# Two-DMA weight and mask chunk loads with an (r, g) partition layout, earlier x reloads, and bias staged in the output ring

A Trainium2 kernel in raw Bass, reviewed for correctness before it was run.

## The reference

~~~python
import numpy as np
import jax
import jax.numpy as jnp
def _softmax(x, axis=-1):
    return jax.nn.softmax(x, axis=axis)
def _gelu(x):
    return jax.nn.gelu(x, approximate=True)
def _silu(x):
    return jax.nn.silu(x)
def _sigmoid(x):
    return jax.nn.sigmoid(x)
def _layernorm(x, axis=-1, eps=1e-05):
    m = jnp.mean(x, axis=axis, keepdims=True)
    v = jnp.var(x, axis=axis, keepdims=True)
    return (x - m) / jnp.sqrt(v + eps)
def _scatter_add(tgt, idx, src, axis=0):
    return tgt.at[idx].add(src)
def _segment_sum(src, seg, n):
    return jax.ops.segment_sum(src, seg, n)
kernel_name = 'mk_cond_resid_d1_seqx_r4_7cbe75'
def setup_inputs(seed: int=0):
    np.random.seed(seed)
    _w = jnp.asarray
    def _rec_inputs():
        import jax
        import jax.numpy as jnp
        _rk = jax.random.key(seed)
        x = 7.22e-05 + 1 * jax.random.normal(jax.random.fold_in(_rk, 1), (32, 256, 256), jnp.float32)
        _lenS = 256 - jax.random.randint(jax.random.fold_in(_rk, 7), (32,), 0, max(1, 256 // 4) + 1, jnp.int32)
        _lenS2 = 256 - jax.random.randint(jax.random.fold_in(_rk, 8), (32,), 0, max(1, 256 // 4) + 1, jnp.int32)
        cond_8 = jax.random.uniform(jax.random.fold_in(_rk, 11), (32, 8), jnp.float32, 0.0, 0.999837)
        return (x, cond_8)
    x, cond_8 = _rec_inputs()
    def _L0_cond_setup():
        import jax, jax.numpy as jnp
        import numpy as np
        key = jax.random.key(seed)
        k1, k2, k3, k4, k5 = jax.random.split(key, 5)
        B, N, T, O, G = (32, 64, 256, 256, 8)
        x = jax.random.normal(k1, (B, N, T), dtype=jnp.float32)
        y = jax.random.uniform(k2, (B, G), dtype=jnp.float32)
        weight = jax.random.normal(k3, (G, O, T), dtype=jnp.float32) * (1.0 / np.sqrt(T))
        mask = jax.random.uniform(k4, (O, T), dtype=jnp.float32)
        bias = jax.random.normal(k5, (O,), dtype=jnp.float32)
        return {'x': x, 'y': y, 'weight': weight, 'mask': mask, 'bias': bias}
    _L0_cond_all = _L0_cond_setup()
    _L0_cond_in = {k: v for k, v in _L0_cond_all.items() if k in ('weight', 'mask', 'bias')}
    del _L0_cond_all
    return {'x': x, 'cond_8': cond_8, 'L0_cond_weight': _L0_cond_in['weight'], 'L0_cond_mask': _L0_cond_in['mask'], 'L0_cond_bias': _L0_cond_in['bias']}
def reference(x, cond_8, L0_cond_weight, L0_cond_mask, L0_cond_bias):
    import jax
    import jax.numpy as jnp
    def _L0_cond_ref(x, y, weight, mask, bias):
        import jax, jax.numpy as jnp
        import numpy as np
        masked_w = weight * mask[None, :, :]
        w_bot = jnp.einsum('bg,got->bot', y, masked_w)
        return jnp.einsum('bnt,bot->bno', x, w_bot) + bias
    x = x + _L0_cond_ref(x, cond_8, L0_cond_weight, L0_cond_mask, L0_cond_bias)
    return x
_drawn_inputs = setup_inputs
def setup_inputs(seed=0):
    import zlib
    import numpy as np
    out = dict(_drawn_inputs(seed))
    spreads = {}
    factors = {}
    for name, (base, spread) in spreads.items():
        noise = np.random.default_rng([zlib.crc32(name.encode()), seed]).standard_normal(out[name].shape)
        drawn = base * np.exp(spread * noise) if base else spread * noise
        out[name] = jnp.asarray(drawn.astype(out[name].dtype))
    for name, factor in factors.items():
        out[name] = (out[name] * factor).astype(out[name].dtype)
    return out
~~~

## The kernel before

This version passed the check below.

~~~python
from contextlib import ExitStack
import concourse.bass as bass
from concourse import mybir
P = 128
F32 = mybir.dt.float32
F32R = mybir.dt.float32r
ALU = mybir.AluOpType
ACT = mybir.ActivationFunctionType
AX_X = mybir.AxisListType.X
BANK = 512
XS = 4
CH = 2
def conditional_residual(nc, x, cond, weight, mask, bias, out):
    B, N, T = x.shape
    G, O, _ = weight.shape
    R = P // G
    Q = O // R
    KC = T // P
    J = N // P
    PAIRS = B // 2
    CHUNKS = Q // CH
    GEN = CHUNKS * KC
    LOADS = 16 * (1 + G) * (CHUNKS // XS)
    PAIR = 2 * J * T
    assert O == N == T and B * R == BANK and CH * BANK == PAIR == KC * BANK and J * O == BANK
    assert PAIRS % XS == 0 and CHUNKS % XS == 0
    x_dram = x.rearrange("(i b) (p j) t -> i p b (j t)", b=2, j=J)
    out_dram = out.rearrange("(i b) (p j) o -> i p b (j o)", b=2, j=J)
    weight_dram = weight.rearrange("g (r q) t -> (g r) (q t)", q=Q)
    mask_dram = mask.rearrange("(r q) t -> r (q t)", q=Q)
    with ExitStack() as ctx:
        def sb(name, shape, dt=F32):
            return ctx.enter_context(nc.sbuf_tensor(name, shape, dt))
        def psum(name, shape):
            return ctx.enter_context(nc.psum_tensor(name, shape, F32))
        def sem(name):
            return ctx.enter_context(nc.semaphore(name))
        w_hi = sb("w_hi", [P, KC, B, Q, R], F32R)
        w_lo = sb("w_lo", [P, KC, B, Q, R], F32R)
        mw_hi = sb("mw_hi", [P, 2, CH, T], F32R)
        mw_lo = sb("mw_lo", [P, 2, CH, T], F32R)
        y_hi = sb("y_hi", [P, B, R], F32R)
        y_lo = sb("y_lo", [P, B, R], F32R)
        x_ring = sb("x_ring", [P, XS, PAIR])
        out_ring = sb("out_ring", [P, XS, PAIR])
        xt_hi = sb("xt_hi", [P, XS, KC, 2, J, P], F32R)
        xt_lo = sb("xt_lo", [P, XS, KC, 2, J, P], F32R)
        bias_rows = sb("bias_rows", [P, O])
        ident = sb("ident", [P, P])
        cond_rows = sb("cond_rows", [B, G])
        cond_wide = sb("cond_wide", [B, G, R])
        diag = sb("diag", [P, R])
        yt_hi = sb("yt_hi", [P, B], F32R)
        yt_lo = sb("yt_lo", [P, B])
        transposes = psum("transposes", [P, 2, PAIR])
        products = psum("products", [P, 2, PAIR])
        cond_loaded = sem("cond_loaded")
        bias_loaded = sem("bias_loaded")
        ident_zeroed = sem("ident_zeroed")
        ident_ready = sem("ident_ready")
        cond_widened = sem("cond_widened")
        yt_ready = sem("yt_ready")
        yt_hi_ready = sem("yt_hi_ready")
        y_parts_ready = sem("y_parts_ready")
        y_ready = sem("y_ready")
        slot_moved = [sem(f"slot_moved{s}") for s in range(XS)]
        masked = sem("masked")
        mw_hi_ready = sem("mw_hi_ready")
        mw_lo_ready = sem("mw_lo_ready")
        x_loaded = [sem(f"x_loaded{s}") for s in range(XS)]
        transposed = sem("transposed")
        xt_hi_ready = sem("xt_hi_ready")
        xt_lo_ready = sem("xt_lo_ready")
        x_biased = sem("x_biased")
        products_ready = sem("products_ready")
        w_hi_ready = sem("w_hi_ready")
        evacuated = sem("evacuated")
        block = ctx.enter_context(nc.Block())
        def stage(slot):
            whole = out_ring[:, slot, :].rearrange("p (w f) -> p w f", w=2)
            return whole[:, 0, :], whole[:, 1, :]
        @block.sync
        def _(sp):
            def load_chunk(c):
                raw, masks = stage(c % XS)
                if c >= XS:
                    sp.wait_ge(mw_lo_ready, c - XS + 1)
                cols = slice(c * CH * T, (c + 1) * CH * T)
                sp.dma_start(raw, weight_dram[:, cols]).then_inc(slot_moved[c % XS], 16)
                for g in range(G):
                    sp.dma_start(masks[g * R:(g + 1) * R, :], mask_dram[:, cols]).then_inc(slot_moved[c % XS], 16)
            def load_pair(i, slot):
                sp.dma_start(x_ring[:, slot, :].rearrange("p (b f) -> p b f", b=2),
                             x_dram[i]).then_inc(x_loaded[slot], 16)
            sp.dma_start(cond_rows[:], cond).then_inc(cond_loaded, 16)
            load_chunk(0)
            load_chunk(1)
            load_pair(0, 0)
            load_chunk(2)
            load_pair(1, 1)
            sp.dma_start(bias_rows[:], bias.rearrange("(a o) -> a o", a=1).broadcast_to([P, O])).then_inc(bias_loaded, 16)
            load_chunk(3)
            for c in range(XS, CHUNKS):
                load_chunk(c)
            load_pair(2, 2)
            load_pair(3, 3)
            def finish_pair(r, s, more):
                i = r * XS + s
                sp.wait_ge(evacuated, GEN + i + 1)
                sp.dma_start(out_dram[i], out_ring[:, s, :].rearrange("p (b f) -> p b f", b=2)).then_inc(slot_moved[s], 16)
                if more:
                    load_pair(i + XS, s)
            with sp.Fori(0, PAIRS // XS - 1) as r:
                for s in range(XS):
                    finish_pair(r, s, True)
            for s in range(XS):
                finish_pair(PAIRS // XS - 1, s, False)
            for s in range(XS):
                sp.wait_ge(slot_moved[s], LOADS + 16 * (PAIRS // XS))
        @block.gpsimd
        def _(pool):
            nc.gpsimd.memset(ident[:], 0.0).then_inc(ident_zeroed, 1)
            pool.wait_ge(ident_zeroed, 1)
            nc.gpsimd.affine_select(out=ident[:], in_=ident[:], compare_op=ALU.not_equal, fill=1.0, base=0,
                                    pattern=[[-1, P]], channel_multiplier=1).then_inc(ident_ready, 1)
            def mask_chunk(c):
                raw, masks = stage(c % XS)
                pool.wait_ge(slot_moved[c % XS], 16 * (1 + G) * (c // XS + 1))
                nc.gpsimd.tensor_tensor(raw, raw, masks, ALU.mult).then_inc(masked, 1)
            def low_chunk(c):
                raw, _ = stage(c % XS)
                pool.wait_ge(mw_hi_ready, c + 1)
                if c >= 2:
                    pool.wait_ge(products_ready, KC * (c - 1))
                nc.gpsimd.tensor_tensor(mw_lo[:, c % 2].rearrange("p q t -> p (q t)"), raw,
                                        mw_hi[:, c % 2].rearrange("p q t -> p (q t)").bitcast(F32),
                                        ALU.subtract).then_inc(mw_lo_ready, 1)
            mask_chunk(0)
            for c in range(CHUNKS):
                if c + 1 < CHUNKS:
                    mask_chunk(c + 1)
                low_chunk(c)
            pool.wait_ge(bias_loaded, 16)
            def add_bias(r, s):
                pool.wait_ge(transposed, r * XS + s + 1)
                rows = x_ring[:, s, :].rearrange("p (a o) -> p a o", o=O)
                nc.gpsimd.tensor_tensor(rows, rows, bias_rows[:].unsqueeze(1).broadcast_to([P, 2 * J, O]),
                                        ALU.add).then_inc(x_biased, 1)
            with pool.Fori(0, PAIRS // XS) as r:
                for s in range(XS):
                    add_bias(r, s)
        @block.tensor
        def _(pe):
            def transpose_pair(i, s, landed):
                pe.wait_ge(x_loaded[s % XS], landed)
                if not isinstance(i, int) or i >= 2:
                    pe.wait_ge(xt_lo_ready, i - 1)
                for k in range(KC):
                    for b in range(2):
                        for j in range(J):
                            src = x_ring[:, s % XS, :].rearrange("p (b j t) -> p b j t", b=2, j=J)
                            dst = transposes[:, s % 2, :].rearrange("p (k b j n) -> p k b j n", k=KC, b=2, j=J)
                            last = nc.tensor.transpose(dst[:, k, b, j, :], src[:, b, j, k * P:(k + 1) * P], ident[:])
                last.then_inc(transposed, 1)
            def weigh_chunk(c):
                pe.wait_ge(mw_hi_ready, c + 1)
                pe.wait_ge(mw_lo_ready, c + 1)
                for k in range(KC):
                    if c >= 1:
                        pe.wait_ge(evacuated, KC * (c - 1) + k + 1)
                    for q in range(CH):
                        high = mw_hi[:, c % 2, q, k * P:(k + 1) * P]
                        low = mw_lo[:, c % 2, q, k * P:(k + 1) * P]
                        dst = products[:, k, q * BANK:(q + 1) * BANK]
                        ym, yl = (y[:].rearrange("p b r -> p (b r)") for y in (y_hi, y_lo))
                        nc.tensor.matmul(dst, high, ym, start=True, stop=False)
                        nc.tensor.matmul(dst, high, yl, start=False, stop=False)
                        last = nc.tensor.matmul(dst, low, ym, start=False, stop=True)
                    last.then_inc(products_ready, 1)
            def multiply_pair(i, s):
                pe.wait_ge(xt_lo_ready, i + 1)
                pe.wait_ge(evacuated, GEN + i - 1)
                for b in range(2):
                    for j in range(J):
                        dst = products[:, s % 2, (b * J + j) * O:(b * J + j + 1) * O]
                        for k in range(KC):
                            high, low = xt_hi[:, s, k, b, j, :], xt_lo[:, s, k, b, j, :]
                            wh, wl = (w[:, k, 2 * i + b].rearrange("p q r -> p (q r)") for w in (w_hi, w_lo))
                            nc.tensor.matmul(dst, high, wh, start=(k == 0), stop=False)
                            nc.tensor.matmul(dst, high, wl, start=False, stop=False)
                            last = nc.tensor.matmul(dst, low, wh, start=False, stop=(k == KC - 1))
                last.then_inc(products_ready, 1)
            pe.wait_ge(ident_ready, 1)
            pe.wait_ge(cond_widened, 1)
            nc.tensor.transpose(transposes[:, 1, 0:B], cond_wide[:].rearrange("b g r -> b (g r)"),
                                ident[0:B, 0:B]).then_inc(yt_ready, 1)
            pe.wait_ge(y_ready, 2)
            weigh_chunk(0)
            weigh_chunk(1)
            transpose_pair(0, 0, 16)
            weigh_chunk(2)
            transpose_pair(1, 1, 16)
            for c in range(3, CHUNKS):
                weigh_chunk(c)
            pe.wait_ge(evacuated, GEN)
            with pe.Fori(0, PAIRS // XS - 1) as r:
                for s in range(XS):
                    i = r * XS + s
                    transpose_pair(i + 2, s + 2, 16 * (r + (s + 2) // XS + 1))
                    multiply_pair(i, s)
            r = PAIRS // XS - 1
            for s in range(XS):
                i = r * XS + s
                if i + 2 < PAIRS:
                    transpose_pair(i + 2, s + 2, 16 * (r + 1))
                multiply_pair(i, s)
        @block.scalar
        def _(act):
            act.wait_ge(yt_ready, 1)
            nc.scalar.copy(yt_hi[:], transposes[:, 1, 0:B]).then_inc(yt_hi_ready, 1)
            def high_chunk(c):
                raw, _ = stage(c % XS)
                act.wait_ge(masked, c + 1)
                if c >= 2:
                    act.wait_ge(products_ready, KC * (c - 1))
                nc.scalar.copy(mw_hi[:, c % 2].rearrange("p q t -> p (q t)"), raw).then_inc(mw_hi_ready, 1)
            def high_weights(c):
                for k in range(KC):
                    act.wait_ge(products_ready, KC * c + k + 1)
                    nc.scalar.copy(w_hi[:, k, :, CH * c:CH * (c + 1), :].rearrange("p b q r -> p q b r"),
                                   products[:, k, :].rearrange("p (q b r) -> p q b r", q=CH, r=R)
                                   ).then_inc(w_hi_ready, 1)
            def high_pair(i, s):
                act.wait_ge(transposed, i + 1)
                if not isinstance(i, int) or i >= XS:
                    act.wait_ge(products_ready, GEN + i - XS + 1)
                nc.scalar.copy(xt_hi[:, s % XS].rearrange("p k b j n -> p (k b j n)"),
                               transposes[:, s % 2, :]).then_inc(xt_hi_ready, 1)
            high_chunk(0)
            high_chunk(1)
            for c in range(CHUNKS):
                high_weights(c)
                if c + 2 < CHUNKS:
                    high_chunk(c + 2)
                if c in (1, 2):
                    high_pair(c - 1, c - 1)
            with act.Fori(0, PAIRS // XS - 1) as r:
                for s in range(XS):
                    high_pair(r * XS + s + 2, s + 2)
            r = PAIRS // XS - 1
            for s in range(XS - 2):
                high_pair(r * XS + s + 2, s + 2)
        @block.vector
        def _(dve):
            dve.wait_ge(cond_loaded, 16)
            nc.vector.tensor_copy(cond_wide[:], cond_rows[:].unsqueeze(2).broadcast_to([B, G, R])).then_inc(cond_widened, 1)
            dve.wait_ge(ident_ready, 1)
            nc.vector.tensor_reduce(diag[:], ident[:].rearrange("p (g r) -> p r g", r=R), axis=AX_X,
                                    op=ALU.add).then_inc(y_parts_ready, 1)
            dve.wait_ge(yt_hi_ready, 1)
            nc.vector.tensor_tensor(yt_lo[:], transposes[:, 1, 0:B], yt_hi[:].bitcast(F32),
                                    ALU.subtract).then_inc(y_parts_ready, 1)
            dve.wait_ge(y_parts_ready, 2)
            for y, yt in ((y_hi, yt_hi[:].bitcast(F32)), (y_lo, yt_lo[:])):
                nc.vector.tensor_tensor(y[:], yt.unsqueeze(2).broadcast_to([P, B, R]),
                                        diag[:].unsqueeze(1).broadcast_to([P, B, R]), ALU.mult).then_inc(y_ready, 1)
            def low_weights(c):
                for k in range(KC):
                    dve.wait_ge(w_hi_ready, KC * c + k + 1)
                    high, low = (w[:, k, :, CH * c:CH * (c + 1), :].rearrange("p b q r -> p q b r") for w in (w_hi, w_lo))
                    nc.vector.tensor_tensor(low, products[:, k, :].rearrange("p (q b r) -> p q b r", q=CH, r=R),
                                            high.bitcast(F32), ALU.subtract).then_inc(evacuated, 1)
            def low_pair(i, s):
                dve.wait_ge(xt_hi_ready, i + 1)
                high, low = (xt[:, s % XS].rearrange("p k b j n -> p (k b j n)") for xt in (xt_hi, xt_lo))
                nc.vector.tensor_tensor(low, transposes[:, s % 2, :], high.bitcast(F32),
                                        ALU.subtract).then_inc(xt_lo_ready, 1)
            def finish_pair(r, s):
                i = r * XS + s
                dve.wait_ge(products_ready, GEN + i + 1)
                dve.wait_ge(x_biased, i + 1)
                dve.wait_ge(slot_moved[s], LOADS + 16 * r)
                split = {"a": 2 * J, "r": R}
                nc.vector.tensor_tensor(
                    out_ring[:, s, :].rearrange("p (a r q) -> p a r q", **split),
                    products[:, s % 2, :].rearrange("p (a q r) -> p a r q", **split),
                    x_ring[:, s, :].rearrange("p (a r q) -> p a r q", **split), ALU.add).then_inc(evacuated, 1)
            for c in range(CHUNKS):
                low_weights(c)
                if c in (1, 2):
                    low_pair(c - 1, c - 1)
            with dve.Fori(0, PAIRS // XS - 1) as r:
                for s in range(XS):
                    low_pair(r * XS + s + 2, s + 2)
                    finish_pair(r, s)
            r = PAIRS // XS - 1
            for s in range(XS):
                if s + 2 < XS:
                    low_pair(r * XS + s + 2, s + 2)
                finish_pair(r, s)
_INS = ["x", "cond_8", "L0_cond_weight", "L0_cond_mask", "L0_cond_bias"]
def kernel(**inputs):
    import numpy as np
    import concourse.bacc as bacc
    from concourse.bass_utils import run_bass_kernel_spmd
    nc = bacc.Bacc("TRN2", target_bir_lowering=False, num_devices=1)
    arrays, args = {}, []
    for name in _INS:
        a = np.ascontiguousarray(inputs[name])
        arrays[f"in_{name}"] = a
        args.append(nc.dram_tensor(f"in_{name}", a.shape, mybir.dt.from_np(a.dtype), kind="ExternalInput").ap())
    shape = inputs["x"].shape
    out = nc.dram_tensor("out", shape, F32, kind="ExternalOutput").ap()
    conditional_residual(nc, *args, out)
    result = run_bass_kernel_spmd(nc, [arrays], core_ids=[0])
    return result.results[0]["out"]
~~~

## The change

Each weight chunk now arrives with two DMAs instead of nine: the weight is read as `r g (q t)`, and the mask is read once with a zero-step broadcast over `g`. The condition rows and the selector `diag` are rebuilt for the same `(r g)` partition order. GpSimd writes x plus bias into `out_ring`, where VectorE adds the product in place. An x slot is therefore free once it is biased, and the next pair can load before the current one is stored. The first two x pairs also load and transpose one chunk earlier.

~~~diff
--- before.py
+++ after.py
@@ -19,15 +19,15 @@
     J = N // P
     PAIRS = B // 2
     CHUNKS = Q // CH
     GEN = CHUNKS * KC
-    LOADS = 16 * (1 + G) * (CHUNKS // XS)
+    LOADS = 16 * 2 * (CHUNKS // XS)
     PAIR = 2 * J * T
     assert O == N == T and B * R == BANK and CH * BANK == PAIR == KC * BANK and J * O == BANK
     assert PAIRS % XS == 0 and CHUNKS % XS == 0
     x_dram = x.rearrange("(i b) (p j) t -> i p b (j t)", b=2, j=J)
     out_dram = out.rearrange("(i b) (p j) o -> i p b (j o)", b=2, j=J)
-    weight_dram = weight.rearrange("g (r q) t -> (g r) (q t)", q=Q)
+    weight_dram = weight.rearrange("g (r q) t -> r g (q t)", q=Q)
     mask_dram = mask.rearrange("(r q) t -> r (q t)", q=Q)
     with ExitStack() as ctx:
         def sb(name, shape, dt=F32):
             return ctx.enter_context(nc.sbuf_tensor(name, shape, dt))
@@ -47,9 +47,9 @@
         xt_lo = sb("xt_lo", [P, XS, KC, 2, J, P], F32R)
         bias_rows = sb("bias_rows", [P, O])
         ident = sb("ident", [P, P])
         cond_rows = sb("cond_rows", [B, G])
-        cond_wide = sb("cond_wide", [B, G, R])
+        cond_wide = sb("cond_wide", [B, R, G])
         diag = sb("diag", [P, R])
         yt_hi = sb("yt_hi", [P, B], F32R)
         yt_lo = sb("yt_lo", [P, B])
         transposes = psum("transposes", [P, 2, PAIR])
@@ -85,37 +85,37 @@
                 raw, masks = stage(c % XS)
                 if c >= XS:
                     sp.wait_ge(mw_lo_ready, c - XS + 1)
                 cols = slice(c * CH * T, (c + 1) * CH * T)
-                sp.dma_start(raw, weight_dram[:, cols]).then_inc(slot_moved[c % XS], 16)
-                for g in range(G):
-                    sp.dma_start(masks[g * R:(g + 1) * R, :], mask_dram[:, cols]).then_inc(slot_moved[c % XS], 16)
+                sp.dma_start(raw, weight_dram[:, :, cols]).then_inc(slot_moved[c % XS], 16)
+                sp.dma_start(masks, mask_dram[:, cols].unsqueeze(1).broadcast_to([R, G, CH * T])
+                             ).then_inc(slot_moved[c % XS], 16)
             def load_pair(i, slot):
                 sp.dma_start(x_ring[:, slot, :].rearrange("p (b f) -> p b f", b=2),
                              x_dram[i]).then_inc(x_loaded[slot], 16)
             sp.dma_start(cond_rows[:], cond).then_inc(cond_loaded, 16)
             load_chunk(0)
+            load_pair(0, 0)
             load_chunk(1)
-            load_pair(0, 0)
+            load_pair(1, 1)
             load_chunk(2)
-            load_pair(1, 1)
             sp.dma_start(bias_rows[:], bias.rearrange("(a o) -> a o", a=1).broadcast_to([P, O])).then_inc(bias_loaded, 16)
             load_chunk(3)
             for c in range(XS, CHUNKS):
                 load_chunk(c)
             load_pair(2, 2)
             load_pair(3, 3)
-            def finish_pair(r, s, more):
-                i = r * XS + s
+            def store_pair(i, s):
                 sp.wait_ge(evacuated, GEN + i + 1)
                 sp.dma_start(out_dram[i], out_ring[:, s, :].rearrange("p (b f) -> p b f", b=2)).then_inc(slot_moved[s], 16)
-                if more:
+            with sp.Fori(0, PAIRS // XS - 1) as r:
+                for s in range(XS):
+                    i = r * XS + s
+                    sp.wait_ge(x_biased, i + 1)
                     load_pair(i + XS, s)
-            with sp.Fori(0, PAIRS // XS - 1) as r:
-                for s in range(XS):
-                    finish_pair(r, s, True)
+                    store_pair(i, s)
             for s in range(XS):
-                finish_pair(PAIRS // XS - 1, s, False)
+                store_pair(PAIRS - XS + s, s)
             for s in range(XS):
                 sp.wait_ge(slot_moved[s], LOADS + 16 * (PAIRS // XS))
         @block.gpsimd
         def _(pool):
@@ -124,9 +124,9 @@
             nc.gpsimd.affine_select(out=ident[:], in_=ident[:], compare_op=ALU.not_equal, fill=1.0, base=0,
                                     pattern=[[-1, P]], channel_multiplier=1).then_inc(ident_ready, 1)
             def mask_chunk(c):
                 raw, masks = stage(c % XS)
-                pool.wait_ge(slot_moved[c % XS], 16 * (1 + G) * (c // XS + 1))
+                pool.wait_ge(slot_moved[c % XS], 16 * 2 * (c // XS + 1))
                 nc.gpsimd.tensor_tensor(raw, raw, masks, ALU.mult).then_inc(masked, 1)
             def low_chunk(c):
                 raw, _ = stage(c % XS)
                 pool.wait_ge(mw_hi_ready, c + 1)
@@ -142,10 +142,11 @@
                 low_chunk(c)
             pool.wait_ge(bias_loaded, 16)
             def add_bias(r, s):
                 pool.wait_ge(transposed, r * XS + s + 1)
-                rows = x_ring[:, s, :].rearrange("p (a o) -> p a o", o=O)
-                nc.gpsimd.tensor_tensor(rows, rows, bias_rows[:].unsqueeze(1).broadcast_to([P, 2 * J, O]),
+                pool.wait_ge(slot_moved[s], LOADS + 16 * r)
+                rows, biased = (ring[:, s, :].rearrange("p (a o) -> p a o", o=O) for ring in (x_ring, out_ring))
+                nc.gpsimd.tensor_tensor(biased, rows, bias_rows[:].unsqueeze(1).broadcast_to([P, 2 * J, O]),
                                         ALU.add).then_inc(x_biased, 1)
             with pool.Fori(0, PAIRS // XS) as r:
                 for s in range(XS):
                     add_bias(r, s)
@@ -191,18 +192,15 @@
                             last = nc.tensor.matmul(dst, low, wh, start=False, stop=(k == KC - 1))
                 last.then_inc(products_ready, 1)
             pe.wait_ge(ident_ready, 1)
             pe.wait_ge(cond_widened, 1)
-            nc.tensor.transpose(transposes[:, 1, 0:B], cond_wide[:].rearrange("b g r -> b (g r)"),
+            nc.tensor.transpose(transposes[:, 1, 0:B], cond_wide[:].rearrange("b r g -> b (r g)"),
                                 ident[0:B, 0:B]).then_inc(yt_ready, 1)
             pe.wait_ge(y_ready, 2)
-            weigh_chunk(0)
-            weigh_chunk(1)
-            transpose_pair(0, 0, 16)
-            weigh_chunk(2)
-            transpose_pair(1, 1, 16)
-            for c in range(3, CHUNKS):
+            for c in range(CHUNKS):
                 weigh_chunk(c)
+                if c < 2:
+                    transpose_pair(c, c, 16)
             pe.wait_ge(evacuated, GEN)
             with pe.Fori(0, PAIRS // XS - 1) as r:
                 for s in range(XS):
                     i = r * XS + s
@@ -241,10 +239,10 @@
             for c in range(CHUNKS):
                 high_weights(c)
                 if c + 2 < CHUNKS:
                     high_chunk(c + 2)
-                if c in (1, 2):
-                    high_pair(c - 1, c - 1)
+                if c < 2:
+                    high_pair(c, c)
             with act.Fori(0, PAIRS // XS - 1) as r:
                 for s in range(XS):
                     high_pair(r * XS + s + 2, s + 2)
             r = PAIRS // XS - 1
@@ -252,11 +250,11 @@
                 high_pair(r * XS + s + 2, s + 2)
         @block.vector
         def _(dve):
             dve.wait_ge(cond_loaded, 16)
-            nc.vector.tensor_copy(cond_wide[:], cond_rows[:].unsqueeze(2).broadcast_to([B, G, R])).then_inc(cond_widened, 1)
+            nc.vector.tensor_copy(cond_wide[:], cond_rows[:].unsqueeze(1).broadcast_to([B, R, G])).then_inc(cond_widened, 1)
             dve.wait_ge(ident_ready, 1)
-            nc.vector.tensor_reduce(diag[:], ident[:].rearrange("p (g r) -> p r g", r=R), axis=AX_X,
+            nc.vector.tensor_reduce(diag[:], ident[:].rearrange("p (r g) -> p r g", r=R), axis=AX_X,
                                     op=ALU.add).then_inc(y_parts_ready, 1)
             dve.wait_ge(yt_hi_ready, 1)
             nc.vector.tensor_tensor(yt_lo[:], transposes[:, 1, 0:B], yt_hi[:].bitcast(F32),
                                     ALU.subtract).then_inc(y_parts_ready, 1)
@@ -278,18 +276,15 @@
             def finish_pair(r, s):
                 i = r * XS + s
                 dve.wait_ge(products_ready, GEN + i + 1)
                 dve.wait_ge(x_biased, i + 1)
-                dve.wait_ge(slot_moved[s], LOADS + 16 * r)
-                split = {"a": 2 * J, "r": R}
-                nc.vector.tensor_tensor(
-                    out_ring[:, s, :].rearrange("p (a r q) -> p a r q", **split),
-                    products[:, s % 2, :].rearrange("p (a q r) -> p a r q", **split),
-                    x_ring[:, s, :].rearrange("p (a r q) -> p a r q", **split), ALU.add).then_inc(evacuated, 1)
+                result = out_ring[:, s, :].rearrange("p (a r q) -> p a r q", r=R, q=Q)
+                nc.vector.tensor_tensor(result, products[:, s % 2, :].rearrange("p (a q r) -> p a r q", r=R, q=Q),
+                                        result, ALU.add).then_inc(evacuated, 1)
             for c in range(CHUNKS):
                 low_weights(c)
-                if c in (1, 2):
-                    low_pair(c - 1, c - 1)
+                if c < 2:
+                    low_pair(c, c)
             with dve.Fori(0, PAIRS // XS - 1) as r:
                 for s in range(XS):
                     low_pair(r * XS + s + 2, s + 2)
                     finish_pair(r, s)
~~~

## The check

The check is the build for the chip, then a run in the instruction-level simulator with its race detector on. The run must end, and the outputs must be finite and agree with the reference within bounds. The ways it can end:

A. it passes
B. a data race: two accesses to the same memory (SBUF, PSUM or DRAM) that nothing orders, a PSUM bank conflict among them
C. a semaphore race: a wait that different increments can meet, or an increment or clear that is not ordered with a wait and can change what the wait sees
D. deadlock or hang: instructions wait on each other for ever, whether the build finds the cycle, the simulator stops, or the run times out
E. NaN or inf turns up in an output or on the way
F. wrong values: finite, but they differ from the reference by more than the check allows
G. a read of memory that was never written or still holds another tile's data, or an access out of bounds
H. the build refuses the kernel: no space, an operand or instruction that the hardware rules do not allow, or a check of the builder such as low-precision accumulation
I. the chip stops the program with an error

## The review, before the run

Sizes: R=16, G=8, Q=16, KC=2, J=2, PAIRS=16, CHUNKS=8, GEN=16, LOADS=64, PAIR=1024.

**Layout.** Partition p is now r*8+g.
- `weight.rearrange("g (r q) t -> r g (q t)")` gives [16, 8, 4096].
- `cond_wide[b, r, g]` is `cond[b, g]`, so the transpose puts `cond[b, g]` on partition (r g).
- `diag` sums `ident` over g under `"p (r g) -> p r g"`, which gives 1 exactly where p//8 == r.
- The matmul sums over g for matching r, as before, so the column order of `products`, and of `w_hi` and `w_lo`, is unchanged.
- `finish_pair` splits with r=16 and q=16, so a=4 on both sides. This is safe.

**DMA shapes.** This is the place that deserves the least trust. `sp.dma_start(raw, weight_dram[:, :, cols])` pairs a [128, 512] destination with a [16, 8, 512] source that cannot be merged, since r steps 4096 and g steps 65536. The mask load does the same with a zero step in the middle.
- Element counts agree (65536), and the flat order r, g, f matches partition, f.
- Every DMA in the old code had equal shapes on both sides, so it is no evidence that the builder accepts this.
- If the builder demanded equal shapes, it would refuse the kernel. If it split the partition dim of the SBUF side, data would land wrong: the Trainium skill's DMA page says the partition comes from dim 0 only.
- The same page chooses the engine count from each side's own slowest dim, which implies the two patterns are walked separately. Here 128 and 16 give 16 engines.

**`slot_moved`.** Each chunk adds 32 and the mask wait is `16 * 2 * (c // XS + 1)`, that is 32 then 64. The second chunk of a slot is issued only after `mw_lo_ready`, so neither wait can be met by the wrong increments. Stores then add 16 each, one outstanding per slot. The last wait is 64+64=128, which matches four stores.

**`out_ring` reuse from staging to bias.** GpSimd writes slot s at r=0.
- `slot_moved[s]` ≥ 64 covers the load DMAs.
- ScalarE's read of raw is covered by `pool.wait_ge(mw_hi_ready, c + 1)` in `low_chunk`.
- GpSimd's own reads in `low_chunk(4)` and `low_chunk(5)` are covered because `low_chunk(7)` waits for `products_ready` ≥ 12, which needs `mw_lo_ready` ≥ 6.
- For slots 2 and 3, `transposed` ≥ 3 follows `pe.wait_ge(evacuated, GEN)`, so all chunks are finished.

**`out_ring` in the steady state.** GpSimd waits `LOADS + 16 * r` for the previous store, VectorE waits `x_biased`, and SP waits `evacuated`. VectorE's dropped `slot_moved` wait is implied by `x_biased`. The in-place add reads and writes the identical pattern.

**`x_ring`.** Its readers are the transposes and `add_bias`; VectorE no longer reads it. The reload waits `x_biased` ≥ i+1, and GpSimd had waited `transposed` ≥ i+1, so both readers are done. Loads 4 to 15 come from three trips of four. PE's `16 * (r + (s + 2) // XS + 1)` matches.

**Deadlock, prologue.** PE runs weigh 0, transpose 0, weigh 1, transpose 1, weigh 2 onward. ScalarE issues `high_chunk(2)` before `high_pair(0)`, and `weigh_chunk(1)` needs only `mw_hi` 2, `mw_lo` 2 and `evacuated` 1 and 2. VectorE's `low_pair(0)` waits only for work already reachable. SP blocks first at `load_chunk(4)`, after both x pairs and the bias are issued.

**Deadlock, loop.** Load i+4 follows the wait for store i-1. `transpose_pair(i+2)` therefore needs `evacuated` for pair i-3, whose product PE has already issued. No cycle.

**PSUM.** `transpose_pair(1)` overwrites the area that held the transposed condition only after `y_ready` ≥ 2, so both readers are done. The slot reuse waits `xt_lo_ready` ≥ i-1 and `evacuated` ≥ GEN+i-1 are unchanged.

**Space and numerics.** SBUF sizes are the same. Only the association of the bias add moves, from one engine's output tile to another, with the same fp32 sum.

Chances: A 0.68, B 0.04, C 0.02, D 0.02, E 0.01, F 0.04, G 0.03, H 0.15, I 0.01.

Forecast: A

## The result

The version passed the check.

## An earlier try

An earlier version of this change was refused by the build:

~~~text
AssertionError: Cannot rearrange SBTensorHandle or PSumTensorHandle across different partitions
  line 309, in kernel: conditional_residual(nc, *args, out)
  line 82, in conditional_residual: @block.sync
  line 96, in _: load_chunk(0)
  line 90, in load_chunk: sp.dma_start(masks.rearrange("(g r) f -> g r f", g=G),
~~~

From that version to this one:

~~~diff
--- before.py
+++ after.py
@@ -26,7 +26,7 @@
     assert PAIRS % XS == 0 and CHUNKS % XS == 0
     x_dram = x.rearrange("(i b) (p j) t -> i p b (j t)", b=2, j=J)
     out_dram = out.rearrange("(i b) (p j) o -> i p b (j o)", b=2, j=J)
-    weight_dram = weight.rearrange("g (r q) t -> (g r) (q t)", q=Q)
+    weight_dram = weight.rearrange("g (r q) t -> r g (q t)", q=Q)
     mask_dram = mask.rearrange("(r q) t -> r (q t)", q=Q)
     with ExitStack() as ctx:
         def sb(name, shape, dt=F32):
@@ -48,7 +48,7 @@
         bias_rows = sb("bias_rows", [P, O])
         ident = sb("ident", [P, P])
         cond_rows = sb("cond_rows", [B, G])
-        cond_wide = sb("cond_wide", [B, G, R])
+        cond_wide = sb("cond_wide", [B, R, G])
         diag = sb("diag", [P, R])
         yt_hi = sb("yt_hi", [P, B], F32R)
         yt_lo = sb("yt_lo", [P, B])
@@ -86,9 +86,9 @@
                 if c >= XS:
                     sp.wait_ge(mw_lo_ready, c - XS + 1)
                 cols = slice(c * CH * T, (c + 1) * CH * T)
-                sp.dma_start(raw, weight_dram[:, cols]).then_inc(slot_moved[c % XS], 16)
-                sp.dma_start(masks.rearrange("(g r) f -> g r f", g=G),
-                             mask_dram[:, cols].unsqueeze(0).broadcast_to([G, R, CH * T])).then_inc(slot_moved[c % XS], 16)
+                sp.dma_start(raw, weight_dram[:, :, cols]).then_inc(slot_moved[c % XS], 16)
+                sp.dma_start(masks, mask_dram[:, cols].unsqueeze(1).broadcast_to([R, G, CH * T])
+                             ).then_inc(slot_moved[c % XS], 16)
             def load_pair(i, slot):
                 sp.dma_start(x_ring[:, slot, :].rearrange("p (b f) -> p b f", b=2),
                              x_dram[i]).then_inc(x_loaded[slot], 16)
@@ -193,7 +193,7 @@
                 last.then_inc(products_ready, 1)
             pe.wait_ge(ident_ready, 1)
             pe.wait_ge(cond_widened, 1)
-            nc.tensor.transpose(transposes[:, 1, 0:B], cond_wide[:].rearrange("b g r -> b (g r)"),
+            nc.tensor.transpose(transposes[:, 1, 0:B], cond_wide[:].rearrange("b r g -> b (r g)"),
                                 ident[0:B, 0:B]).then_inc(yt_ready, 1)
             pe.wait_ge(y_ready, 2)
             for c in range(CHUNKS):
@@ -251,9 +251,9 @@
         @block.vector
         def _(dve):
             dve.wait_ge(cond_loaded, 16)
-            nc.vector.tensor_copy(cond_wide[:], cond_rows[:].unsqueeze(2).broadcast_to([B, G, R])).then_inc(cond_widened, 1)
+            nc.vector.tensor_copy(cond_wide[:], cond_rows[:].unsqueeze(1).broadcast_to([B, R, G])).then_inc(cond_widened, 1)
             dve.wait_ge(ident_ready, 1)
-            nc.vector.tensor_reduce(diag[:], ident[:].rearrange("p (g r) -> p r g", r=R), axis=AX_X,
+            nc.vector.tensor_reduce(diag[:], ident[:].rearrange("p (r g) -> p r g", r=R), axis=AX_X,
                                     op=ALU.add).then_inc(y_parts_ready, 1)
             dve.wait_ge(yt_hi_ready, 1)
             nc.vector.tensor_tensor(yt_lo[:], transposes[:, 1, 0:B], yt_hi[:].bitcast(F32),
~~~

## Which parts matter

Each of these was run through the same check:

- the change without its part at lines 51 to 91 (from `cond_wide = sb("cond_wide", [B, G, R])`) of the kernel before: was refused by the build ("IndexError: slice (Some(0), Some(512), None) for dimension 1 is out of range [0, 8] for [16, 8, 4096] /   line 309, in kernel: conditional_residual(nc, *args, out) /   line 82, in conditional_residual: @block.sync")
- the change without its part at lines 128 to 147 (from `pool.wait_ge(slot_moved[c % XS], 16 * (1 + G) * (c // XS + 1))`) of the kernel before: deadlocked ("DeadlockException: Deadlock detected! / simulate(): machine quiescent with 27 timeline(s) still parked — deadlock: /   core 0 I-177: parked on SemWait { wait: SyncWait { sync_type: semaphore, id: 109, ant_name: Some("slot_moved0"), wait_mode: sem_ge_imm, wait_value: Some(144), wait_reg: None }, receive_overhead_ns: 35 }")
- the change without its part at lines 256 to 291 (from `nc.vector.tensor_copy(cond_wide[:], cond_rows[:].unsqueeze(2).broadcas`) of the kernel before: failed with a data race ("RaceCondition: Single-core race (core 0) / READ(x_ring) without proper synchronization with prior op WRITE(x_ring) that updates x_loaded0 to 32, but this READ only waited on x_loaded0 >= 16. The prior op is SDMA packets on HWDGE queue of SP (qSPDynamicHW) engines 0,1,2,3,4,5,6,7,8,9,10,11,12,13,14,15 (#22 on engine 0). / Prior Instruction I-94 :  SP DMACopy out=[dt.float32@x_ring_set:[[4096, 128], [512, 2], [1, 512]], R64[SP_bcreg0_lo:SP_bcreg0_hi]] in=[dt.float32@in_x_set:R[SP_tmp_92][[512, 128], [65536, 2], [1, 512]], R64[SP_bcreg0_lo:SP_bcreg0_hi]] qu")

## Why

**Loads.** The earlier try rules out one form of the mask DMA. It viewed the SBUF side as `masks.rearrange("(g r) f -> g r f", g=G)`, and the build refused it: "Cannot rearrange SBTensorHandle or PSumTensorHandle across different partitions". The passing version leaves the destination `masks` as plain [128, 512] and puts the three dims on the DRAM source, `mask_dram[:, cols].unsqueeze(1).broadcast_to([R, G, CH * T])`. The builder accepts the unequal shapes, and the outputs agree with the reference, so the flat order r, g, f lands on partition r*8+g.

**Layout moved as a set.** `weight_dram`, the mask source, `cond_wide` and `diag` all use (r g). Without the part at lines 51 to 91, the old slice `weight_dram[:, cols]` meets the new [16, 8, 4096] view, and the build refuses it with an out-of-range slice. If only `diag` had kept (g r), the selector would pick wrong partitions and the values would be wrong (not run).

**Counts.** Each chunk now adds 2*16 to its slot's semaphore, and both `LOADS` and the wait in `mask_chunk` follow.
- Without the part at lines 128 to 147, GpSimd's first wait in `mask_chunk(0)` asks for 16*9 = 144.
- SP has issued only `load_chunk(0)` on slot 0, worth 32. Its next load there, `load_chunk(4)`, waits for `mw_lo_ready` ≥ 1.
- GpSimd raises `mw_lo_ready` in `low_chunk(0)`, later in its own code than `mask_chunk(0)`.

GpSimd waits for SP and SP for GpSimd. The run deadlocked on `slot_moved0` at 144, as counted.

**Reload of `x_ring`.** SP now reloads a slot after `sp.wait_ge(x_biased, i + 1)`, before the output of that pair is stored. This is sound only because VectorE no longer reads `x_ring`. The remaining readers are the PE transposes and `add_bias`. `add_bias` waits for `transposed`, so `x_biased` covers both.

Without the part at lines 256 to 291, VectorE again reads `x_ring`, and the run fails with a race on it. The write is the one that takes `x_loaded0` to 32. Pair 0 gives 16 and pair 4 gives 32, so it is the reload of slot 0 in trip r=0. The reader is not named; the restored read in `finish_pair` is the one that fits. It waits for the same `x_biased` value that lets SP start the reload.

**`out_ring`.** GpSimd has become its first writer per pair, so the wait for the previous store had to move to GpSimd: `pool.wait_ge(slot_moved[s], LOADS + 16 * r)`. VectorE inherits it through `x_biased`, and SP waits for `evacuated` before storing. At r=0 the same bytes held weights. `low_chunk(7)` waits for `products_ready` ≥ 12, which puts chunks 4 and 5 in the past. `transposed` ≥ 3 comes after `pe.wait_ge(evacuated, GEN)`, which does the same for chunks 6 and 7. Had the moved wait been dropped, GpSimd could write bytes a store was still reading (not run).

**Early pairs.** PE, ScalarE and VectorE all handle pairs 0 and 1 at c = 0 and 1. `transpose_pair(1)` overwrites the transposed condition only after `y_ready` ≥ 2.

**Not settled.** Each left-out part holds several edits, and each run stops at its first failure. The third run says nothing about the reverted `cond_wide` and `diag` layouts or the missing bias. A single mask DMA in (g r) order with an untouched SBUF destination was not run, so r-major order is not shown to be necessary.

## On a chip

Whether the [16, 8, 512] source with a zero step lands as simulated, and whether two DMAs per chunk are faster than nine, is open because no chip run is shown. The Trainium skill's DMA page lets a source repeat and takes SBUF partitions from dim 0 only, and the destinations here keep their partitions in dim 0, so the code fits those rules.

## The review in hindsight

The forecast was right. The step that decided it was the list of readers: "VectorE no longer reads it", joined to the `x_biased` and `transposed` waits. The third left-out run shows how much hangs on that, because the run with that read restored, among other edits, fails with a race on `x_ring`. The `slot_moved` arithmetic of 32 per chunk fits the deadlock at 144, which shows by itself only that 144 is not reached, and the passing run with waits of 32 and 64.

The review put its largest doubt, 0.15 for H, on the unequal DMA shapes. That was reasonable: the refused earlier try failed at the mask load, by splitting the partitions on the SBUF side. The inference from engine counts to how the builder pairs shapes was weak; the passing build and the agreeing outputs close it.

One remark on numerics was loose. The association of the bias add does not change: both versions compute x + bias first and then add the product. What does change is which partitions hold the terms in the weighing matmuls, from (g r) to (r g). The nonzero terms of a column still run in rising g, and the review did not discuss whether their rounding could differ. The check passed with it.

## What to carry to other kernels

When a buffer's reload is moved earlier, list every remaining reader and check that the new wait covers each one; a single reader left on the old buffer was a race here. When the number of DMAs per step changes, recompute every wait and base offset on that semaphore, since one stale wait of 144 against 32 deadlocked. When partitions must be split for a broadcast load, leave the SBUF tensor whole and reshape the DRAM side, and change every tensor that shares the partition order together.
